# A change to a kernel

A Trainium2 kernel in raw Bass. Each change is traced through the code before it is run; then its result is given, and at the end why.

## The inputs

From the reference program:

~~~python
kernel_name = 'mk_conv_seq_d2_conv_nchw512_r2_78c13a'
~~~

The reference program's inputs, by name, type and shape:

~~~text
x: float32 [2, 256, 32, 32]
L0_conv_bn1_g: float32 [256]
L0_conv_bn1_b: float32 [256]
L0_conv_bn2_g: float32 [256]
L0_conv_bn2_b: float32 [256]
L0_conv_qw: float32 [8, 32, 32]
L0_conv_kw: float32 [8, 32, 32]
L0_conv_vw: float32 [8, 32, 32]
L0_conv_out_w: float32 [256, 256]
L0_conv_out_b: float32 [256]
L0_conv_off_dw_w: float32 [32, 1, 6, 6]
L0_conv_off_dw_b: float32 [32]
L0_conv_off_pw_w: float32 [2, 32]
L0_conv_cpb_w1: float32 [2, 64]
L0_conv_cpb_b1: float32 [64]
L0_conv_cpb_w2: float32 [64, 64]
L0_conv_cpb_b2: float32 [64]
L0_conv_cpb_w3: float32 [64, 1]
L0_conv_cpb_b3: float32 [1]
L0_conv_mlp_w1: float32 [1024, 256]
L0_conv_mlp_b1: float32 [1024]
L0_conv_mlp_w2: float32 [256, 1024]
L0_conv_mlp_b2: float32 [256]
L1_conv_W_qkv: float32 [256, 768]
L1_conv_b_qkv: float32 [768]
L1_conv_W_out: float32 [256, 256]
L1_conv_b_out: float32 [256]
~~~

## The kernel

This version passes the check below. Parts that the changes do not touch are left out, as marked.

~~~python
import concourse.bass as bass
from concourse import mybir
from contextlib import ExitStack
import numpy as np
P = 128
B, C, H, W = 2, 256, 32, 32
N = H * W
CT = C // P
T = B * CT
NH, D = 8, 32
G = B * NH
HP = P // D
KD = 8
J = KD * KD
FT = 4 * C // P
TAPS, STRIDE = 6, 4
PLANE = 35
CH = 64
HALF = N // 2
NK = N // P
BN_INV = 1.0 / float(np.sqrt(np.float32(1.0 + 1e-5)))
SCALE = D ** -0.5
CHUNKS, PAIRS = 8, 32
PIECE = 16
AHEADQ, AHEAD1 = 2, 8
HRING, H2RING, BURST, ZRING = 6, 12, 8, 3
Y_BANK = (0, 1, 4, 5, 0, 1, 4, 5)
PARTS_S = [0, 0, 1, 1, 0, 2]
PARTS_W = [0, 1, 0, 1, 2, 0]
NR = len(PARTS_S)
KROWS = 32 + 16 + NR + 3
Q_STACK, K_STACK = [0, 0, 1], [0, 1, 0]
ROWS = D * len(Q_STACK)
HEADS3, PRING, AHEAD_MAX = 3, 6, 14
TURN_LAG, PARTS = 2, 4
QUARTER = N // 4
PE_TAPS = 16
SHORT = (1, 4, 6)
QJ = J // 4
SLOTS = G * NK
VEC = {}
_at = 0
for _n, _w in [("bn1_g", 2), ("bn1_b", 2), ("bn2_g", 2), ("bn2_b", 2), ("out_b", 2), ("mlp_b2", 2), ("b_out", 2),
               ("mlp_b1", 8), ("dw_w", 36), ("dw_b", 1), ("cw1x", 1), ("cw1y", 1), ("cb1", 1), ("zero", 1), ("cb2", 1), ("cw3", 1), ("one_rows", 1), ("cb3", 1), ("pw", 2),
               ("bq", 2), ("bk", 2), ("bv", 2), ("px", 1), ("py", 8)]:
    VEC[_n] = (_at, _w)
    _at += _w
NVEC = _at
def build(nc, d, out):
    fp32, bf16, fp16, fp32r = mybir.dt.float32, mybir.dt.bfloat16, mybir.dt.float16, mybir.dt.float32r
    i32 = mybir.dt.int32
    ALU, ACT, AX = mybir.AluOpType, mybir.ActivationFunctionType, mybir.AxisListType
    ctx = ExitStack()
    with ctx:
        def sb(name, shape, dt=fp32):
            return ctx.enter_context(nc.sbuf_tensor(name, shape, dt))
        def sem(name):
            return ctx.enter_context(nc.semaphore(name))
        def dram(name, shape, dt):
            return nc.dram_tensor(name, shape, dt, kind="Internal").ap()
# ... lines 61 to 69 left out
        X = sb("X", [P, T, N])
        XN = sb("XN", [P, T, N])
# ... lines 72 to 94 left out
        S = sb("S", [P, G, CHUNKS, W], bf16)
        raw = sb("raw", [P, 2, J // 2 * W], fp32r)
        U = [late[:, 3 * N + HALF * i:3 * N + HALF * (i + 1)] for i in range(2)]
# ... lines 98 to 106 left out
        with ExitStack() as first_half:
            BT, m1, m2 = (first_half.enter_context(nc.sbuf_tensor(name, shape, fp32)) for name, shape in (
                ("BT", [P, G, HALF]), ("m1", [P, CT, 4 * C]), ("m2", [P, FT, C])))
            ring = first_half.enter_context(nc.sbuf_tensor("ring", [P, 6, N], fp32))
        xs2 = sb("xs2", [P, T, CT, 2, HALF], fp32r)
        m1lo, m2lo = sb("m1lo", [P, CT, 4 * C], fp32r), sb("m2lo", [P, FT, C], fp32r)
        h1h, h1l = sb("h1h", [P, 4, HALF], fp32r), sb("h1l", [P, 4, HALF], fp32r)
        qk3 = sb("qk3", [P, 2, N], fp32r)
        m1hi, m2hi = (x[:, :, :].rearrange("p a b -> p (a b)") for x in (h1h, h1l))
        m1hi, m2hi = m1hi.rearrange("p (t n) -> p t n", t=CT), m2hi.rearrange("p (f n) -> p f n", f=FT)
        hid_hi, hid_lo = (x[:, :, :].rearrange("p a (c n) -> p (a c) n", n=HALF) for x in (qk3, raw))
        diag = big[:, 4:7, :].rearrange("p a b -> p (a b)")[:, 0:PE_TAPS * P].rearrange("p (i n) -> p i n", n=P)
# ... lines 119 to 129 left out
        ao = big[:, 2:6, :]
        hm = big[:, 6:10, :].rearrange("p a b -> p (a b)").rearrange("p (f n) -> p f n", f=FT)
        spt = [BT[:, 4 + a, 0:HALF // 2].bitcast(bf16) for a in range(3)]
        ps = ctx.enter_context(nc.psum_tensor("ps", [P, 8 * 512], fp32))
        def bank(i, n=1):
            return ps[:, 512 * i:512 * (i + n)]
        z2 = [bank(2 * i, 2) for i in range(ZRING)]
        V1 = bank(6)
        zb = bank(7)
        def v(name, i=0, n=1):
            a = VEC[name][0] + i
            return vec[:, a:a + n]
        ld_vec, ld_bd, ld_w1, ld_late, ld_w2 = (sem(x) for x in ("ld_vec", "ld_bd", "ld_w1", "ld_late", "ld_w2"))
        ld_x = [sem(f"ld_x{b}") for b in range(B)]
# ... lines 144 to 156 left out
        q_copied, qk_ready = sem("q_copied"), sem("qk_ready")
        raw_in, u_ready, v_ready1, z1_added, h1_ready, z2_ready, h2_ready, l3_done = (
            sem(x) for x in ("raw_in", "u_ready", "v_ready1", "z1_added", "h1_ready", "z2_ready", "h2_ready", "l3_done"))
        sf_ready, sf_out, fold_ready, fold_saved, neg_ready = (
            sem(x) for x in ("sf_ready", "sf_out", "fold_ready", "fold_saved", "neg_ready"))
# ... lines 162 to 165 left out
        y_ready, x1_ready, xn2_ready, hid_ready, hid_saved, x2_ready = (
            sem(x) for x in ("y_ready", "x1_ready", "xn2_ready", "hid_ready", "hid_saved", "x2_ready"))
        p_ready, f_hi, f_lo = (sem(x) for x in ("p_ready", "f_hi", "f_lo"))
        parts_out = [sem(f"parts_out{i}") for i in range(PARTS)]
        rec_done, qw_scaled, kv_cleared = sem("rec_done"), sem("qw_scaled"), sem("kv_cleared")
        vv_ready, vv_saved = sem("vv_ready"), sem("vv_saved")
        rT_in = [sem(f"rT_in{i}") for i in range(2)]
        st_in = [sem(f"st_in{i}") for i in range(HEADS3)]
        whi_ready, wlo_ready, xhi_ready, xlo_ready = (sem(x) for x in ("whi_ready", "wlo_ready", "xhi_ready", "xlo_ready"))
        hhi_ready, hlo_ready, out_added = (sem(x) for x in ("hhi_ready", "hlo_ready", "out_added"))
        added, sums_done, half_ready = sem("added"), sem("sums_done"), sem("half_ready")
        tr_ready, m_hi, m_lo, m_in, ones_ready, bo_ready, bo_saved = (
            sem(x) for x in ("tr_ready", "m_hi", "m_lo", "m_in", "ones_ready", "bo_ready", "bo_saved"))
        sc_ready, mx_ready, st_ready, pr_ready, pv_done, o_done = (
            sem(x) for x in ("sc_ready", "mx_ready", "st_ready", "pr_ready", "pv_done", "o_done"))
        fin_ready, fin_saved, stored = (sem(x) for x in ("fin_ready", "fin_saved", "stored"))
        V = big[:, 0:4, :].rearrange("p a b -> p (a b)").rearrange("p (n j d) -> p n j d", j=NK, n=G)
        rT = XN
        part = [[x[:, 2 * i + a, :].bitcast(fp32r) for a in range(2)] for x in (XN, big[:, 4:8, :]) for i in range(2)]
        QS = [h1h[:, 2 * i:2 * i + 2, :].rearrange("p a b -> p (a b)") for i in range(2)] + [qk3[:, 0, :]]
        KS = [h1l[:, 2 * i:2 * i + 2, :].rearrange("p a b -> p (a b)") for i in range(2)] + [qk3[:, 1, :]]
        PT = [big[:, 4 + i, :] for i in range(PRING)]
        PSUMS = [big[:, 11, :], BT[:, 14:16, :].rearrange("p a b -> p (a b)")]
        OT = [big[:, 10, QUARTER * i:QUARTER * (i + 1)] for i in range(2)]
        orec = [big[:, 10, QUARTER * i:QUARTER * (i + 1)] for i in (2, 3)]
        out_v = out.rearrange("b (c p) n -> p b c n", p=P)
        x_v = d["x"].rearrange("b (c p) n -> p b c n", p=P)
        TURN = NK + TURN_LAG
        def turning(x):
            return TURN <= x < TURN + SLOTS and (x - TURN) % NK == 0
        def turned(x):
            return min(max((x - TURN) // NK + 1, 0), G)
        def along_pair(x):
            if x < AHEAD_MAX:
                return (x + turned(x)) % 2
            s = x - AHEAD_MAX
            return (4 * (s // 2) + 2 * (s % 2) + turned(x)) % 3
        def turn_pair(n):
            x = TURN + NK * n
            return x % 2 if x < AHEAD_MAX else (2 * (x - AHEAD_MAX) + n - 1) % 3
        def across_pair(s):
            return (4 * (s // 2) + 2 * (s % 2) + turned(s + AHEAD_MAX) - 1) % 3
        def plane_rows(t, first, n, a):
            at = 9 * t + first // STRIDE + (1 + a) // STRIDE
            return qpad[:, (1 + a) % STRIDE, at:at + n, :]
        def three_columns(rows):
            return rows[:, :, 0:27].rearrange("p i (b j) -> p i b j", b=3)[:, :, :, 0:KD]
        def last_column(rows):
            return rows[:, :, 27:27 + KD]
        def tap_plane(tap):
            ky, kx = divmod(tap, TAPS)
            at = (26, 0, 9, 18)[kx % STRIDE] + kx // STRIDE
            return qpad[:, ky % STRIDE, ky // STRIDE:ky // STRIDE + T * 9, at:at + KD]
        block = ctx.enter_context(nc.Block())
        @block.sync
        def _(sp):
# ... lines 222 to 242 left out
            def load_raw(g):
                for x in range(2):
                    sp.dma_start(raw[CH * x:CH * (x + 1), :, :].bitcast(fp32), sf[g][:, N * x:N * (x + 1)].partition_broadcast(CH)).then_inc(raw_in, 16)
            def send(a):
                sp.wait_ge(sparts_ready, a + 1)
                sp.dma_start(s_d[a].rearrange("r (k n) -> k r n", k=4), spt[a]).then_inc(s_out[a], 16)
            def place(r):
                sp.dma_start(S[r:r + 113:16, :, :, :].rearrange("p g a b -> p g (a b)"), sv[PARTS_S[r]]).then_inc(s_in, 16)
# ... lines 251 to 268 left out
            sp.wait_ge(k_ready, 1)
            for dst, src, n in ((outw, "out_wT", CT), (m1, "m1T", CT), (m2, "m2T", FT), (wqkv, "wqkv", CT), (wout, "wout", CT)):
                sp.dma_start(dst[:, :, :], d[src].rearrange("(t p) n -> p t n", p=P)).then_inc(ld_late, 16)
            for g in range(1, G):
# ... lines 273 to 275 left out
            def send_parts(n):
                which, t = n % 2, n // 2
                dst = (q_d, k_d)[which]
                for a, ready in enumerate((f_hi, f_lo)):
                    sp.wait_ge(ready, n + 1)
                    sp.dma_start(dst[a, P * t:P * (t + 1), :], part[n % PARTS][a].bitcast(fp32)).then_inc(parts_out[n % PARTS], 16)
            def load_keys(n):
                i = n % HEADS3
                for r in range(len(Q_STACK)):
                    sp.dma_start(KS[i][D * r:D * (r + 1), :].bitcast(fp32), k_d[K_STACK[r], D * n:D * (n + 1), :]).then_inc(st_in[i], 16)
            def move_max(n):
                sp.wait_ge(m_lo, n + 1)
                for a in range(2):
                    sp.dma_start(QS[n % HEADS3][ROWS + a:ROWS + a + 1, :].rearrange("o (t q) -> o t q", q=P).bitcast(fp32),
                                 mparts[:, a, :].bitcast(fp32)).then_inc(m_in, 16)
            def place_head(n):
                sp.wait_ge(o_done, n + 1)
                row, t = D * (n % HP), n // HP
                for c in range(4):
                    sp.dma_start(rT[row:row + D, t, QUARTER * c:QUARTER * (c + 1)], OT[n % 2][D * c:D * (c + 1), :]).then_inc(rT_in[n % 2], 16)
# ... lines 296 to 324 left out
        def _(pool):
# ... lines 326 to 359 left out
            def split_weights(n):
                pool.wait_ge(whi_ready, 2 * n + 2)
                src, hi, lo = ((m1, m1hi, m1lo), (m2, m2hi, m2lo))[n // 2]
                src, hi, lo = (x[:, :, :].rearrange("p a b -> p (a b)")[:, N * (n % 2):N * (n % 2 + 1)] for x in (src, hi, lo))
                pool.tensor_tensor(lo, src, hi.bitcast(fp32), ALU.subtract).then_inc(wlo_ready, 1)
# ... lines 365 to 376 left out
            pool.wait_ge(ones_ready, 1)
            pool.wait_ge(out_added, T * FT)
            for i in range(HEADS3):
                pool.tensor_copy(KS[i][ROWS:ROWS + 2, :], ones[ROWS:ROWS + 2, 0:1].to_broadcast((2, N))).then_inc(ones_ready, 1)
            pool.wait_ge(ones_ready, 1 + HEADS3)
            for j in range(SLOTS // 2):
                pool.wait_ge(pr_ready, 2 * j + 2)
                if j >= 2:
# ... lines 385 to 387 left out
        def _(act):
# ... lines 389 to 416 left out
            def piece(p, d):
                half = HALF // 4 * (p % 2)
                return raw[:, d, :].bitcast(fp32).rearrange("p (k n) -> p k n", k=4)[:, :, half:half + HALF // 4]
            def first_sums(p):
                act.wait_ge(raw_in, 32 * (p // 2 + 1))
                if p >= 2:
                    act.wait_ge(h1_ready, PIECE * (p - 1))
                act.activation(U[p % 2][:, :].rearrange("p (k n) -> p k n", k=4), piece(p, 0), ACT.Identity,
                               scale=v("cw1x")).then_inc(u_ready, 1)
                act.activation(V2[p % 2][:, :].rearrange("p (k n) -> p k n", k=4), piece(p, 1), ACT.Identity,
                               scale=v("cw1y"), bias=v("cb1")).then_inc(u_ready, 1)
            def first_bounds(p):
                if p > 0:
                    act.wait_ge(h1_ready, PIECE * p - 1)
                act.activation(V1.rearrange("p (k n) -> p k n", k=4), piece(p, 1), ACT.Identity, scale=neg[:, 0:1],
                               bias=neg[:, 1:2]).then_inc(v_ready1, 1)
# ... lines 433 to 445 left out
                act.activation(vs[J * i:J * (i + 1), :, :, D * i:D * (i + 1)],
                               bank(5)[J * i:J * (i + 1), :].rearrange("p (t c o) -> p t c o", t=T, c=2)[:, :, :, D * i:D * (i + 1)],
                               ACT.Identity).then_inc(v_saved, 1)
            def relu2(m):
                act.activation(h2[m % H2RING], z2[m % ZRING], ACT.Relu, bias=v("cb2") if m % 2 else 0.0).then_inc(h2_ready, 1)
            for m in range(PAIRS * G):
                act.wait_ge(z2_ready, m + 1)
                if m >= H2RING:
                    act.wait_ge(l3_done, (m - H2RING) // BURST + 1)
                relu2(m)
                if m // PIECE + 1 < 2 * G:
                    if m % PIECE == 9:
                        first_sums(m // PIECE + 1)
                        first_bounds(m // PIECE + 1)
            act.wait_ge(ld_late, 16 * 5)
            act.wait_ge(l3_done, PAIRS * G // BURST)
            for u in range(G + 2):
                if 2 <= u < 10:
                    n = u - 2
                    src, dst = ((m1, m1hi), (m2, m2hi))[n // 4]
                    src, dst = (x[:, :, :].rearrange("p a b -> p (a b)")[:, HALF * (n % 4):HALF * (n % 4 + 1)] for x in (src, dst))
                    act.activation(dst, src, ACT.Identity).then_inc(whi_ready, 1)
                if u < G:
                    act.wait_ge(shifted, u + 1)
                    act.activation(prob[u % 4], prob[u % 4], ACT.Exp).then_inc(exped, 1)
                if u >= 2:
                    e = u - 2
                    t, i = e // 4, e % 4
                    act.wait_ge(aT_ready, e + 1)
                    if i == 0 and t >= 2:
                        act.wait_ge(o_ready, t - 1)
                    act.activation(att[t % 2][:, :, :, P * i:P * (i + 1)], bank(2 + e % 2).rearrange("p (h c q) -> p h c q", h=2, c=2),
                                   ACT.Identity).then_inc(aT_saved, 1)
                    if i == 1 and t >= 1:
                        act.wait_ge(o_ready, t)
                        act.activation(ao[:, t - 1, :], bank(4 + 2 * ((t - 1) % 2), 2), ACT.Identity).then_inc(o_saved, 1)
            act.wait_ge(o_ready, T)
            act.activation(ao[:, T - 1, :], bank(4 + 2 * ((T - 1) % 2), 2), ACT.Identity).then_inc(o_saved, 1)
            for n in range(T):
                for ct in range(CT):
                    b, hf = n // 2, n % 2
                    act.wait_ge(x1_ready, CT * n + ct + 1)
                    for dst, done in ((xs2[:, n, ct, 0, :], xhi_ready), (XN[:, CT * b + ct, HALF * hf:HALF * (hf + 1)], xn2_ready)):
                        act.activation(dst, X[:, CT * b + ct, HALF * hf:HALF * (hf + 1)],
                                       ACT.Identity, scale=sc[:, CT + ct:CT + ct + 1], bias=v("bn2_b", ct)).then_inc(done, 1)
            for i in range(T * FT):
                f = i % FT
                act.wait_ge(hid_ready, i + 1)
                if i >= 4:
                    act.wait_ge(out_added, i - 3)
                act.activation(hid_hi[:, i % 4, :], bank(i % 4), ACT.Gelu, bias=v("mlp_b1", f)).then_inc(hhi_ready, 1)
                act.activation(hm[:, f, :], bank(i % 4), ACT.Gelu, bias=v("mlp_b1", f)).then_inc(hid_saved, 1)
            def load_queries(n):
                i = n % HEADS3
                for r in range(len(Q_STACK)):
                    act.dma_start(QS[i][D * r:D * (r + 1), :].bitcast(fp32), q_d[Q_STACK[r], D * n:D * (n + 1), :]).then_inc(st_in[i], 16)
            def save_value(n):
                b, jt = n // NK, n % NK
                act.wait_ge(vv_ready, n + 1)
                act.activation(V[:, NH * b:NH * (b + 1), jt, :], bank(4 + n % 4)[:, 0:C].rearrange("p (n d) -> p n d", d=D),
                               ACT.Identity).then_inc(vv_saved, 1)
            act.wait_ge(qw_scaled, 2)
            for n in range(2 * T):
                which, t = n % 2, n // 2
                act.wait_ge(p_ready, n + 1)
                if n >= PARTS:
                    act.wait_ge(f_lo, n - PARTS + 1)
                    act.wait_ge(parts_out[n % PARTS], 32 * (n // PARTS))
                act.activation(part[n % PARTS][0], bank(2 * (n % 2), 2), ACT.Identity, bias=v(("bq", "bk")[which], t % CT)).then_inc(f_hi, 1)
                save_value(n)
                if n == 3:
                    act.wait_ge(parts_out[0], 32)
                    for h in range(HEADS3):
                        load_queries(h)
            def max_high(n):
                act.wait_ge(tr_ready, n + 1)
                if n >= 1:
                    act.wait_ge(m_in, 32 * n)
                act.activation(mparts[:, 0, :], bank(2 * turn_pair(n))[0:NK, 0:P], ACT.Identity).then_inc(m_hi, 1)
            for n in range(NK, 2 * NK):
                save_value(n)
            max_high(0)
            for s in range(SLOTS):
                if turning(s + AHEAD_MAX):
                    max_high(turned(s + AHEAD_MAX) - 1)
                act.wait_ge(st_ready, s + 1)
                if s >= PRING:
                    act.wait_ge(pv_done, s - PRING + 1)
                    act.wait_ge(added, (s - PRING) // 2 + 1)
                if s % 2 == 0:
                    act.activation(PT[s % PRING][:, 0:HALF], bank(2 * across_pair(s)), ACT.Exp).then_inc(half_ready, 1)
                    act.activation(PT[s % PRING][:, HALF:N], bank(2 * across_pair(s) + 1), ACT.Exp).then_inc(pr_ready, 1)
                else:
                    act.activation(PT[s % PRING], bank(2 * across_pair(s), 2), ACT.Exp).then_inc(pr_ready, 1)
                if s % NK == NK - 1 and HEADS3 <= s // NK + 3 < G:
                    load_queries(s // NK + 3)
        @block.vector
        def _(dve):
            chain = [0]
            def link(ins):
                chain[0] += 1
                ins.then_inc(dve_chain, 1)
                dve.wait_ge(dve_chain, chain[0])
# ... lines 549 to 618 left out
            def bound1(m):
                c, w, hf = m % PAIRS // 4, m % 4 // 2, m % 2
                shape = (P, 2, HALF // W, W)
                r5 = "p (w y c q) -> p w y c q"
                u, b = (x.rearrange(r5, w=2, y=2, c=4)[:, w, :, c % 4, :] for x in (U[m // PIECE % 2][:, :], V1))
                dve.tensor_tensor(h1[m % HRING].rearrange("p (y a b) -> p y a b", y=2, b=W), u.unsqueeze(2).to_broadcast(shape),
                                  b[:, :, HALF // W * hf:HALF // W * (hf + 1)].unsqueeze(3).to_broadcast(shape), ALU.max).then_inc(h1_ready, 1)
            def relu1(m):
                dve.wait_ge(z1_added, m // 2 + 1)
                dve.tensor_scalar(h1[m % HRING], h1[m % HRING], 0.0, None, ALU.max).then_inc(h1_ready, 1)
            def save_bias(g):
                dve.wait_ge(l3_done, PAIRS // BURST * (g + 1))
                dve.tensor_scalar(BT[:, g, :], zb, v("cb3"), None, ALU.add).then_inc(bias_saved, 1)
            dve.sem_inc(bias_saved, 1)
            dve.wait_ge(kv_ready, 1)
            for m in range(PAIRS * G + AHEAD1):
                if m < PAIRS * G:
                    if m % PIECE == 0:
                        dve.wait_ge(u_ready, 2 * m // PIECE + 1)
# ... lines 638 to 640 left out
                    else:
                        if m >= HRING:
                            dve.wait_ge(z2_ready, m - HRING + 1)
                        bound1(m)
                g = (m - AHEAD1 + 1) // PAIRS - 1
                if 0 <= g < G - 1 and (m - AHEAD1 + 1) % PAIRS == 0:
                    save_bias(g)
            shape = (P, NK, J)
            for u in range(G + 1):
# ... lines 650 to 664 left out
                if u < G:
# ... lines 666 to 668 left out
                    dve.tensor_tensor(prob[u % 4].rearrange("p (i j) -> p i j", j=J), sim,
                                      smax[u % 2][:, :].unsqueeze(2).to_broadcast(shape), ALU.subtract).then_inc(shifted, 1)
            def split_x(r):
                n, ct = r // CT, r % CT
                b, hf = n // 2, n % 2
                dve.wait_ge(xhi_ready, r + 1)
                dve.wait_ge(xn2_ready, r + 1)
                dve.tensor_tensor(xs2[:, n, ct, 1, :], XN[:, CT * b + ct, HALF * hf:HALF * (hf + 1)],
                                  xs2[:, n, ct, 0, :].bitcast(fp32), ALU.subtract).then_inc(xlo_ready, 1)
            for n in range(T):
                b, hf = n // 2, n % 2
                for ct in range(CT):
                    r = CT * n + ct
                    xs = X[:, CT * b + ct, HALF * hf:HALF * (hf + 1)]
                    dve.wait_ge(y_ready, r + 1)
                    dve.scalar_tensor_tensor(xs, bank(Y_BANK[r]), v("out_b", ct), xs, ALU.add, ALU.add).then_inc(x1_ready, 1)
                    if r > 0:
                        split_x(r - 1)
            split_x(CT * T - 1)
            def finish_mlp(n):
                b, hf = n // 2, n % 2
                for ct in range(CT):
                    xs = X[:, CT * b + ct, HALF * hf:HALF * (hf + 1)]
                    dve.wait_ge(out_added, FT * (n + 1))
                    dve.scalar_tensor_tensor(xs, bank(4 + (CT * n + ct) % 4), v("mlp_b2", ct), xs, ALU.add, ALU.add).then_inc(x2_ready, 1)
            for i in range(T * FT):
                dve.wait_ge(hhi_ready, i + 1)
                dve.wait_ge(hid_saved, i + 1)
                dve.tensor_tensor(hid_lo[:, i % 4, :], hm[:, i % FT, :], hid_hi[:, i % 4, :].bitcast(fp32), ALU.subtract).then_inc(hlo_ready, 1)
                if i % FT == 1 and i > FT:
                    finish_mlp(i // FT - 1)
            dve.wait_ge(bo_ready, 1)
            dve.tensor_tensor(bo[:, :], bank(5)[:, 0:CT], v("b_out", 0, CT), ALU.add).then_inc(bo_saved, 1)
            finish_mlp(T - 1)
            def maxes(x):
                n, it = x // NK, x % NK
                dve.wait_ge(sc_ready, x + 1)
                if it == 0 and n >= HEADS3:
                    dve.wait_ge(tr_ready, n - HEADS3 + 1)
                dve.tensor_reduce(amax[n % HEADS3][:, it:it + 1], bank(2 * along_pair(x), 2), AX.X, ALU.max, negate=True).then_inc(mx_ready, 1)
            def max_low(n):
                dve.wait_ge(m_hi, n + 1)
                dve.tensor_tensor(mparts[:, 1, :], bank(2 * turn_pair(n))[0:NK, 0:P], mparts[:, 0, :].bitcast(fp32),
                                  ALU.subtract).then_inc(m_lo, 1)
            def invert(n, c):
                if c == 0:
                    dve.wait_ge(pv_done, NK * (n + 1))
                    dve.wait_ge(sums_done, NK // 2 * (n + 1))
                w = QUARTER // 4
                dve.reciprocal(orec[n % 2][:, w * c:w * (c + 1)],
                               bank(6 + n % 2)[:, QUARTER + w * c:QUARTER + w * (c + 1)]).then_inc(rec_done, 1)
            def divide(n):
                dve.wait_ge(rec_done, 4 * (n + 1))
                if n >= 2:
                    dve.wait_ge(rT_in[n % 2], 64 * (n // 2))
                dve.tensor_tensor(OT[n % 2], bank(6 + n % 2)[:, 0:QUARTER], orec[n % 2], ALU.mult).then_inc(o_done, 1)
            dve.wait_ge(qw_scaled, 2)
            for n in range(2 * T):
                which, t = n % 2, n // 2
                i = n % PARTS
                dve.wait_ge(f_hi, n + 1)
                dve.scalar_tensor_tensor(part[i][1], bank(2 * (n % 2), 2), v(("bq", "bk")[which], t % CT), part[i][0].bitcast(fp32),
                                         ALU.add, ALU.subtract).then_inc(f_lo, 1)
            for x in range(SLOTS + AHEAD_MAX + NK + TURN_LAG):
                if turning(x):
                    max_low(turned(x) - 1)
                if x < SLOTS:
                    maxes(x)
                n, c = (x - AHEAD_MAX - NK - 4) // NK, (x - AHEAD_MAX - NK - 4) % NK
                if 0 <= n < G and c < 4:
                    invert(n, c)
                elif 0 <= n < G and c == 4:
                    divide(n)
            for n in range(2 * T):
                b, ct, hf = n // 4, n // 2 % 2, n % 2
                xs = X[:, CT * b + ct, HALF * hf:HALF * (hf + 1)]
                dve.wait_ge(fin_ready, n + 1)
                dve.scalar_tensor_tensor(xs, bank(n % 4), bo[:, ct:ct + 1], xs, ALU.add, ALU.add).then_inc(fin_saved, 1)
        @block.tensor
        def _(pe):
            pe.wait_ge(ld_vec, 64)
            pe.wait_ge(ld_w2, 16 * 3)
# ... lines 751 to 791 left out
            for k in range(NK):
                pe.wait_ge(ws_ready, k + 1)
                for t in range(T):
                    for h in range(HP):
                        g = HP * t + h
                        last = pe.matmul(ps[D * h:D * (h + 1), 512 + J * t:512 + J * (t + 1)],
                                         xnT[:, t, P * k + D * h:P * k + D * (h + 1)], wsm[:, k, J * g:J * (g + 1)],
                                         start=(k == 0 and t == 0), stop=(k == NK - 1), skip_group_check=True)
            last.then_inc(kv_ready, 1)
            pe.wait_ge(kv_saved, 1)
# ... lines 802 to 809 left out
            def offset(m):
                g, c, w, hf = m // PAIRS, m % PAIRS // 4, m % 4 // 2, m % 2
                rows = HALF // W
                for y in range(2):
                    for x in range(2):
                        pe.matmul(z2[m % ZRING][CH * y:CH * (y + 1), HALF * x:HALF * (x + 1)],
                                  wl1[CH * x:CH * x + KROWS, 2 * w + y, :],
                                  S[CH * x:CH * x + KROWS, g, c, rows * hf:rows * (hf + 1)].unsqueeze(2).to_broadcast((KROWS, rows, W)),
                                  start=True, stop=False, skip_group_check=True)
            def layer2(m):
                for y in range(2):
                    for x in range(2):
                        last = pe.matmul(z2[m % ZRING][CH * y:CH * (y + 1), HALF * x:HALF * (x + 1)], w2[CH * x:CH * (x + 1), :],
                                         h1[m % HRING][CH * x:CH * (x + 1), HALF * y:HALF * (y + 1)],
                                         start=(m % 2 == 1), stop=True, skip_group_check=True)
                last.then_inc(z2_ready, 1)
            def layer3(m):
                a = 31 - 2 * (m % PAIRS // 2)
                for k in range(4):
                    last = pe.matmul(zb[32 * k:32 * (k + 1), :], w3s[:, a:a + 32],
                                     h2[(m + k // 2) % H2RING][:, HALF * (k % 2):HALF * (k % 2 + 1)],
                                     start=(m % PAIRS == 0), stop=(m % PAIRS == PAIRS - 2))
                return last
# ... lines 833 to 848 left out
            for m in range(PAIRS * G + AHEADQ):
# ... lines 850 to 860 left out
                if n > 0 and n % BURST == 0:
                    if n % PAIRS == BURST:
                        pe.wait_ge(bias_saved, n // PAIRS + 1)
                    if n == PAIRS * G:
                        pe.wait_ge(h2_ready, n - 1)
# ... lines 866 to 869 left out
                    for i in range(n - BURST, n, 2):
                        last = layer3(i)
                    last.then_inc(l3_done, 1)
            def values(t):
                pe.wait_ge(aT_saved, 4 * (t + 1))
                if t == 1:
                    pe.wait_ge(bias_saved, G + 1)
                if t >= 2:
                    pe.wait_ge(o_saved, t - 1)
                for hf in range(2):
                    for c in range(2):
                        a = 512 * (4 + 2 * (t % 2) + hf)
                        last = pe.matmul(ps[2 * D * c:2 * D * (c + 1), a:a + HALF], vs[:, t, c, :], att[t % 2][:, hf, c, :],
                                         start=True, stop=True)
                last.then_inc(o_ready, 1)
            def project(r):
                n, ct = r // CT, r % CT
                b, hf = n // 2, n % 2
                if r == 0:
                    pe.wait_ge(ld_late, 16 * 5)
                if r < 2:
                    pe.wait_ge(shifted, G - 1 + r)
                elif r >= 4:
                    pe.wait_ge(x1_ready, r - 3)
                pe.wait_ge(o_saved, 3 if r in (2, 3) else CT * (b + 1))
                for kt in range(CT):
                    last = pe.matmul(bank(Y_BANK[r]), outw[:, kt, P * ct:P * (ct + 1)], ao[:, CT * b + kt, HALF * hf:HALF * (hf + 1)],
                                     start=(kt == 0), stop=(kt == CT - 1))
                last.then_inc(y_ready, 1)
            for u in range(G):
                if u + 2 < G:
                    sims(u + 2)
                if u % 4 == 0 and u > 0:
                    values(u // 4 - 1)
                pe.wait_ge(normed, u + 1)
# ... lines 905 to 914 left out
            THREE = ((0, 0), (0, 1), (1, 0))
            def hidden(i):
                n, f = i // FT, i % FT
                if f == 0:
                    pe.wait_ge(xhi_ready, CT * (n + 1))
                    pe.wait_ge(xlo_ready, CT * (n + 1))
                if i < 2:
                    pe.wait_ge(x1_ready, 5 + i)
                elif i < 4:
                    pe.wait_ge(aT_saved, G + i - 3)
                else:
                    pe.wait_ge(hid_saved, i - 3)
                for kt in range(CT):
                    for a, b in THREE:
                        last = pe.matmul(bank(i % 4), (m1hi, m1lo)[a][:, kt, P * f:P * (f + 1)], xs2[:, n, kt, b, :],
                                         start=(kt == 0 and a + b == 0), stop=(kt == CT - 1 and a == 1))
                last.then_inc(hid_ready, 1)
            def mlp_out(i):
                n, f = i // FT, i % FT
                if f == 0 and n >= 2:
                    pe.wait_ge(x2_ready, CT * (n - 1))
                elif f == 0:
                    pe.wait_ge(x1_ready, CT * T)
                pe.wait_ge(hhi_ready, i + 1)
                pe.wait_ge(hlo_ready, i + 1)
                for ct in range(CT):
                    for a, b in THREE:
                        last = pe.matmul(bank(4 + (CT * n + ct) % 4), (m2hi, m2lo)[a][:, f, P * ct:P * (ct + 1)],
                                         (hid_hi, hid_lo)[b][:, i % 4, :],
                                         start=(f == 0 and a + b == 0), stop=(f == FT - 1 and a == 1))
                last.then_inc(out_added, 1)
            pe.wait_ge(wlo_ready, 4)
            wv = wqkv[:, :, :].rearrange("p t (k n) -> p t k n", k=3)
            for i in range(T * FT + 2):
                if i < T * FT:
                    hidden(i)
                if i == T * FT:
                    pe.wait_ge(x2_ready, CT * (T - 1))
                    for ct in range(CT):
                        for kt in range(CT):
                            last = pe.matmul(bank(5)[:, ct:ct + 1], wout[:, kt, P * ct:P * (ct + 1)], v("bv", kt), start=(kt == 0), stop=(kt == CT - 1))
                    last.then_inc(bo_ready, 1)
                if i >= 2:
                    mlp_out(i - 2)
            def project3(n):
                which, t = n % 2, n // 2
                b, mt = t // CT, t % CT
                pe.wait_ge(x2_ready, CT * CT * (b + 1))
                if n >= 2:
                    pe.wait_ge(f_lo, n - 1)
                for hf in range(2):
                    for kt in range(CT):
                        last = pe.matmul(bank(2 * (n % 2) + hf), wv[:, kt, which, P * mt:P * (mt + 1)],
                                         X[:, CT * b + kt, HALF * hf:HALF * (hf + 1)], start=(kt == 0), stop=(kt == CT - 1))
                last.then_inc(p_ready, 1)
            def value(n):
                b, jt = n // NK, n % NK
                if n == 1:
                    pe.wait_ge(bo_saved, 1)
                elif n == 2:
                    pe.wait_ge(x2_ready, CT * T)
                elif n >= 4:
                    pe.wait_ge(vv_saved, n - 3)
                for kt in range(CT):
                    last = pe.matmul(bank(4 + n % 4)[:, 0:C], X[:, CT * b + kt, P * jt:P * (jt + 1)], wv[:, kt, 2, :],
                                     start=(kt == 0), stop=(kt == CT - 1))
                last.then_inc(vv_ready, 1)
            def along(x):
                n, it = x // NK, x % NK
                if it == 0:
                    pe.wait_ge(st_in[n % HEADS3], 96 * (n // HEADS3 + 1))
                if 2 <= x < AHEAD_MAX and not turning(x - 1):
                    pe.wait_ge(mx_ready, x if turning(x) else x - 1)
                elif 2 <= x < AHEAD_MAX:
                    pe.wait_ge(m_lo, 1)
                elif x < 2:
                    pass
                elif turning(x):
                    pe.wait_ge(mx_ready, x)
                elif x == AHEAD_MAX:
                    pe.wait_ge(mx_ready, x - 1)
                elif x % 2 == 0:
                    pe.wait_ge(pr_ready, x - AHEAD_MAX)
                for hf in range(2):
                    if x > AHEAD_MAX and x % 2 == 1:
                        pe.wait_ge((half_ready, pr_ready)[hf], ((x - AHEAD_MAX + 1) // 2, x - AHEAD_MAX)[hf])
                    last = pe.matmul(bank(2 * along_pair(x) + hf), QS[n % HEADS3][0:ROWS, P * it:P * (it + 1)],
                                     KS[n % HEADS3][0:ROWS, HALF * hf:HALF * (hf + 1)], start=True, stop=True)
                last.then_inc(sc_ready, 1)
            def turn(n):
                pe.wait_ge(mx_ready, NK * (n + 1))
                if n < G - 1:
                    pe.wait_ge(mx_ready, TURN + NK * n - 1)
                else:
                    pe.wait_ge(pr_ready, TURN + NK * n - AHEAD_MAX - 2)
                pe.transpose(bank(2 * turn_pair(n))[0:NK, 0:P], amax[n % HEADS3][:, :], ident[:, :]).then_inc(tr_ready, 1)
            def across(s):
                n, kt = s // NK, s % NK
                if kt == 0:
                    pe.wait_ge(m_in, 32 * (n + 1))
                x = s + AHEAD_MAX
                if turning(x):
                    pe.wait_ge(pr_ready, s)
                elif turning(x - 1):
                    pe.wait_ge(m_lo, turned(x))
                elif s == 0:
                    pe.wait_ge(mx_ready, AHEAD_MAX)
                elif s > 1 and x - 1 <= SLOTS:
                    pe.wait_ge(mx_ready, x - 1)
                elif s > 1:
                    pe.wait_ge(pr_ready, s - 2)
                for hf in range(2):
                    last = pe.matmul(bank(2 * across_pair(s) + hf), KS[n % HEADS3][0:ROWS + 2, P * kt:P * (kt + 1)],
                                     QS[n % HEADS3][0:ROWS + 2, HALF * hf:HALF * (hf + 1)], start=True, stop=True)
                last.then_inc(st_ready, 1)
            def weigh(s):
                n, kt = s // NK, s % NK
                if kt == 0 and n >= 2:
                    pe.wait_ge(o_done, n - 1)
                pe.wait_ge(pr_ready, s + 1)
                for c in range(4):
                    last = pe.matmul(bank(6 + n % 2)[D * c:D * (c + 1), 0:QUARTER], V[:, n, kt, :],
                                     PT[s % PRING][:, QUARTER * c:QUARTER * (c + 1)],
                                     start=(kt == 0), stop=(kt == NK - 1), skip_group_check=True)
                last.then_inc(pv_done, 1)
            def sums(j):
                n = j // (NK // 2)
                pe.wait_ge(added, j + 1)
                for c in range(4):
                    last = pe.matmul(bank(6 + n % 2)[D * c:D * (c + 1), QUARTER:2 * QUARTER], ones[:, :],
                                     PSUMS[j % 2][:, QUARTER * c:QUARTER * (c + 1)],
                                     start=False, stop=(j % (NK // 2) == NK // 2 - 1), skip_group_check=True)
                last.then_inc(sums_done, 1)
            pe.wait_ge(qw_scaled, 2)
            pe.wait_ge(hid_saved, T * FT)
            for n in range(2 * T):
                project3(n)
                value(n)
            pe.wait_ge(f_lo, 2 * T)
            for x in range(AHEAD_MAX):
                if x < NK:
                    value(NK + x)
                if turning(x):
                    turn(0)
                along(x)
            pe.wait_ge(vv_saved, 2 * NK)
            pe.wait_ge(ones_ready, 1 + HEADS3)
            for r in range(SLOTS // 2 + 2):
                for s in (2 * r, 2 * r + 1):
                    x = s + AHEAD_MAX
                    if turning(x):
                        turn(turned(x) - 1)
                    if s < SLOTS:
                        across(s)
                    if x < SLOTS:
                        along(x)
                if 0 < r <= SLOTS // 2:
                    weigh(2 * r - 2)
                    weigh(2 * r - 1)
                if r >= 2:
                    sums(r - 2)
            pe.wait_ge(mx_ready, SLOTS)
            pe.wait_ge(pr_ready, SLOTS)
            for n in range(2 * T):
                b, ct, hf = n // 4, n // 2 % 2, n % 2
                if n % 4 == 0:
                    for i in range(2):
                        pe.wait_ge(rT_in[i], 32 * NH * (b + 1))
                if n >= 4:
                    pe.wait_ge(fin_saved, n - 3)
                for kt in range(CT):
                    last = pe.matmul(bank(n % 4), wout[:, kt, P * ct:P * (ct + 1)], rT[:, CT * b + kt, HALF * hf:HALF * (hf + 1)],
                                     start=(kt == 0), stop=(kt == CT - 1))
                last.then_inc(fin_ready, 1)
def kernel(**inputs):
# ... lines 1090 to 1095 left out
    def col(x):
        return x.reshape(-1, P).T
    def rep(x, n):
        return _np.tile(x, (n, 1))
    bqkv = a[L1 + "b_qkv"].reshape(NH, 3, D)
    part = _np.arange(P)
    vecs = _np.concatenate([
# ... lines 1103 to 1124 left out
    arrays = {
        "x": a["x"].reshape(B, C, N), "vecs": vecs, "ident": _np.eye(P, dtype=_np.float32),
        "gridj": _np.stack([_np.stack([j % KD, j // KD])[r // G, QJ * k:QJ * (k + 1)] for k in range(4) for r in range(2 * G)]).astype(_np.float32),
        "gridq": _np.tile(gq, (P, 1)),
# ... lines 1129 to 1131 left out
        "out_wT": a[L0 + "out_w"].T, "m1T": a[L0 + "mlp_w1"].T, "m2T": a[L0 + "mlp_w2"].T,
        "wqkv": a[L1 + "W_qkv"].reshape(C, NH, 3, D).transpose(0, 2, 1, 3).reshape(C, 3 * C), "wout": a[L1 + "W_out"],
    }
    arrays = {k: _np.ascontiguousarray(v) for k, v in arrays.items()}
    nc = _bacc.Bacc("TRN2", target_bir_lowering=False, num_devices=1)
    d = {k: nc.dram_tensor("in_" + k, v.shape, _mybir.dt.from_np(v.dtype), kind="ExternalInput").ap() for k, v in arrays.items()}
    out = nc.dram_tensor("out", (B, C, N), _mybir.dt.float32, kind="ExternalOutput").ap()
    build(nc, d, out)
    r = _run(nc, [{"in_" + k: v for k, v in arrays.items()}], core_ids=[0])
    return _np.asarray(r.results[0]["out"]).reshape(B, C, H, W)
~~~

## The check

Each version is built for the chip and then run in the instruction-level simulator with its race detector on. The run must end, and the outputs must be finite and agree with the reference within bounds. A version can fail by a data race, a semaphore race, a deadlock, NaN or inf, wrong values, a read of memory that it has not written, or a refusal by the build. The simulator fills memory that was never written with NaN and refuses most reads of bytes that still belong to an earlier tile. The race detector takes semaphore waits and drains, with what follows from them, as order. Queue order serves between TensorE's matmuls and transposes, except in the row-tile case below; on another engine it does not order a compute instruction's write after an earlier compute instruction's read, whatever the distance. It also counts as data races, when nothing orders them, two engines on one PSUM bank and 32-partition quadrant, reads included; two matmuls from different row tiles of one tiling mode into one bank and quadrant; and two Pool instructions in which different Q7 cores both read or both write the same 16 partitions, the cores being counted from each operand's start partition. A wait on an engine's compute instruction covers its earlier compute instructions. Most reads of SBUF or PSUM bytes last written under another tensor's name are refused, padding included.

## Change 1, to the kernel above

~~~diff
--- before.py
+++ after.py
@@ -32,6 +32,7 @@
 Q_STACK, K_STACK = [0, 0, 1], [0, 1, 0]
 ROWS = D * len(Q_STACK)
 HEADS3, PRING, AHEAD_MAX = 3, 6, 14
+EARLY = 6
 TURN_LAG, PARTS = 2, 4
 QUARTER = N // 4
 PE_TAPS = 16
@@ -196,6 +197,8 @@
         def turned(x):
             return min(max((x - TURN) // NK + 1, 0), G)
         def along_pair(x):
+            if x < EARLY:
+                return 2
             if x < AHEAD_MAX:
                 return (x + turned(x)) % 2
             s = x - AHEAD_MAX
@@ -458,10 +461,10 @@
                         first_sums(m // PIECE + 1)
                         first_bounds(m // PIECE + 1)
             act.wait_ge(ld_late, 16 * 5)
-            act.wait_ge(l3_done, PAIRS * G // BURST)
             for u in range(G + 2):
                 if 2 <= u < 10:
                     n = u - 2
+                    act.wait_ge(l3_done, PAIRS * G // BURST)
                     src, dst = ((m1, m1hi), (m2, m2hi))[n // 4]
                     src, dst = (x[:, :, :].rearrange("p a b -> p (a b)")[:, HALF * (n % 4):HALF * (n % 4 + 1)] for x in (src, dst))
                     act.activation(dst, src, ACT.Identity).then_inc(whi_ready, 1)
@@ -481,15 +484,18 @@
                         act.activation(ao[:, t - 1, :], bank(4 + 2 * ((t - 1) % 2), 2), ACT.Identity).then_inc(o_saved, 1)
             act.wait_ge(o_ready, T)
             act.activation(ao[:, T - 1, :], bank(4 + 2 * ((T - 1) % 2), 2), ACT.Identity).then_inc(o_saved, 1)
-            for n in range(T):
+            def normed_x(n):
                 for ct in range(CT):
                     b, hf = n // 2, n % 2
                     act.wait_ge(x1_ready, CT * n + ct + 1)
                     for dst, done in ((xs2[:, n, ct, 0, :], xhi_ready), (XN[:, CT * b + ct, HALF * hf:HALF * (hf + 1)], xn2_ready)):
                         act.activation(dst, X[:, CT * b + ct, HALF * hf:HALF * (hf + 1)],
                                        ACT.Identity, scale=sc[:, CT + ct:CT + ct + 1], bias=v("bn2_b", ct)).then_inc(done, 1)
+            normed_x(0)
             for i in range(T * FT):
                 f = i % FT
+                if f == 2 and i // FT < T - 1:
+                    normed_x(i // FT + 1)
                 act.wait_ge(hid_ready, i + 1)
                 if i >= 4:
                     act.wait_ge(out_added, i - 3)
@@ -502,7 +508,7 @@
             def save_value(n):
                 b, jt = n // NK, n % NK
                 act.wait_ge(vv_ready, n + 1)
-                act.activation(V[:, NH * b:NH * (b + 1), jt, :], bank(4 + n % 4)[:, 0:C].rearrange("p (n d) -> p n d", d=D),
+                act.activation(V[:, NH * b:NH * (b + 1), jt, :], bank(6 + n % 2)[:, 0:C].rearrange("p (n d) -> p n d", d=D),
                                ACT.Identity).then_inc(vv_saved, 1)
             act.wait_ge(qw_scaled, 2)
             for n in range(2 * T):
@@ -682,9 +688,8 @@
                     xs = X[:, CT * b + ct, HALF * hf:HALF * (hf + 1)]
                     dve.wait_ge(y_ready, r + 1)
                     dve.scalar_tensor_tensor(xs, bank(Y_BANK[r]), v("out_b", ct), xs, ALU.add, ALU.add).then_inc(x1_ready, 1)
-                    if r > 0:
-                        split_x(r - 1)
-            split_x(CT * T - 1)
+                    if r in (2, 3):
+                        split_x(r - 2)
             def finish_mlp(n):
                 b, hf = n // 2, n % 2
                 for ct in range(CT):
@@ -692,6 +697,9 @@
                     dve.wait_ge(out_added, FT * (n + 1))
                     dve.scalar_tensor_tensor(xs, bank(4 + (CT * n + ct) % 4), v("mlp_b2", ct), xs, ALU.add, ALU.add).then_inc(x2_ready, 1)
             for i in range(T * FT):
+                if i % FT == 3 and i // FT < T - 1:
+                    for ct in range(CT):
+                        split_x(CT * (i // FT + 1) + ct)
                 dve.wait_ge(hhi_ready, i + 1)
                 dve.wait_ge(hid_saved, i + 1)
                 dve.tensor_tensor(hid_lo[:, i % 4, :], hm[:, i % FT, :], hid_hi[:, i % 4, :].bitcast(fp32), ALU.subtract).then_inc(hlo_ready, 1)
@@ -726,13 +734,16 @@
             for n in range(2 * T):
                 which, t = n % 2, n // 2
                 i = n % PARTS
+                for x in range(2 * (n - 2 * T) + EARLY, 2 * (n - 2 * T) + EARLY + 2):
+                    if x >= 0:
+                        maxes(x)
                 dve.wait_ge(f_hi, n + 1)
                 dve.scalar_tensor_tensor(part[i][1], bank(2 * (n % 2), 2), v(("bq", "bk")[which], t % CT), part[i][0].bitcast(fp32),
                                          ALU.add, ALU.subtract).then_inc(f_lo, 1)
             for x in range(SLOTS + AHEAD_MAX + NK + TURN_LAG):
                 if turning(x):
                     max_low(turned(x) - 1)
-                if x < SLOTS:
+                if EARLY <= x < SLOTS:
                     maxes(x)
                 n, c = (x - AHEAD_MAX - NK - 4) // NK, (x - AHEAD_MAX - NK - 4) % NK
                 if 0 <= n < G and c < 4:
@@ -962,33 +973,41 @@
                 pe.wait_ge(x2_ready, CT * CT * (b + 1))
                 if n >= 2:
                     pe.wait_ge(f_lo, n - 1)
+                early = 2 * (n - 2 * T) + EARLY
                 for hf in range(2):
                     for kt in range(CT):
                         last = pe.matmul(bank(2 * (n % 2) + hf), wv[:, kt, which, P * mt:P * (mt + 1)],
                                          X[:, CT * b + kt, HALF * hf:HALF * (hf + 1)], start=(kt == 0), stop=(kt == CT - 1))
+                    if hf == 0 and early >= 0:
+                        along(early)
                 last.then_inc(p_ready, 1)
+                value(n)
+                if early >= 0:
+                    along(early + 1)
             def value(n):
                 b, jt = n // NK, n % NK
-                if n == 1:
-                    pe.wait_ge(bo_saved, 1)
-                elif n == 2:
+                if n == 0:
                     pe.wait_ge(x2_ready, CT * T)
-                elif n >= 4:
-                    pe.wait_ge(vv_saved, n - 3)
+                elif n >= 2:
+                    pe.wait_ge(vv_saved, n - 1)
                 for kt in range(CT):
-                    last = pe.matmul(bank(4 + n % 4)[:, 0:C], X[:, CT * b + kt, P * jt:P * (jt + 1)], wv[:, kt, 2, :],
+                    last = pe.matmul(bank(6 + n % 2)[:, 0:C], X[:, CT * b + kt, P * jt:P * (jt + 1)], wv[:, kt, 2, :],
                                      start=(kt == 0), stop=(kt == CT - 1))
                 last.then_inc(vv_ready, 1)
             def along(x):
                 n, it = x // NK, x % NK
                 if it == 0:
                     pe.wait_ge(st_in[n % HEADS3], 96 * (n // HEADS3 + 1))
-                if 2 <= x < AHEAD_MAX and not turning(x - 1):
+                if x == 0:
+                    pe.wait_ge(bo_saved, 1)
+                elif x < EARLY:
+                    pe.wait_ge(mx_ready, x)
+                elif x < EARLY + 2:
+                    pe.wait_ge(f_lo, 2 * T - (x == EARLY))
+                elif x < AHEAD_MAX and not turning(x - 1):
                     pe.wait_ge(mx_ready, x if turning(x) else x - 1)
-                elif 2 <= x < AHEAD_MAX:
+                elif x < AHEAD_MAX:
                     pe.wait_ge(m_lo, 1)
-                elif x < 2:
-                    pass
                 elif turning(x):
                     pe.wait_ge(mx_ready, x)
                 elif x == AHEAD_MAX:
@@ -1049,11 +1068,8 @@
             pe.wait_ge(hid_saved, T * FT)
             for n in range(2 * T):
                 project3(n)
-                value(n)
-            pe.wait_ge(f_lo, 2 * T)
-            for x in range(AHEAD_MAX):
-                if x < NK:
-                    value(NK + x)
+            for x in range(EARLY, AHEAD_MAX):
+                value(NK + x - EARLY)
                 if turning(x):
                     turn(0)
                 along(x)
~~~

### Trace

1. Hunks in order.
 - `EARLY = 6` is new. `along_pair(x)` returns 2 (banks 4, 5) for x < 6.
 - ACT: `wait_ge(l3_done, 64)` moves from before the `u` loop into its `2 <= u < 10` branch.
 - ACT: `normed_x` replaces the up-front loop. Part 0 runs before the MLP and part n+1 at f == 2; it writes `xs2`, `XN` and increments `xhi_ready`, `xn2_ready`.
 - ACT: `save_value` reads bank 6 + n%2 instead of 4 + n%4.
 - DVE: `split_x` 0, 1 run at r = 2, 3; the rest run at i = 3, 11, 19.
 - DVE: `maxes` 0..5 move into the projection loop, and the later loop starts them at 6.
 - PE: `project3` now calls `along(early)`, `value(n)` and `along(early + 1)`; `value` and `along` get new waits.
 - PE: the last loop becomes `range(EARLY, AHEAD_MAX)` with `value(NK + x - EARLY)`.

2. Moved `l3_done` wait. At u = 0, 1 ACT only runs Exp in place on `prob[u]`, after `wait_ge(shifted, u + 1)`, so DVE has already written those bytes. The copies to `m1hi`/`m2hi`, aliases of `h1h`/`h1l`, start at u = 2 behind the moved wait. Where `prob` is placed is left out, but ACT overwrites nothing that DVE has not just written.

3. `normed_x` and `split_x` counts. ACT issues n = 0 first, then n = 1, 2, 3 at i = 2, 10, 18, so `xhi_ready` reaches 8. `split_x` covers 0, 1, then 2, 3 at i = 3, 4, 5 at i = 11, and 6, 7 at i = 19.
 `hidden(8)` needs `xhi_ready` 4 and `xlo_ready` 4. ACT reaches i = 2 on `hid_ready` 2 and DVE reaches i = 3 on `hhi_ready` 3, both fed by hidden 0..2 and none of them needing `hidden(8)`. No cycle forms.
 Could `finish_mlp(0)` overwrite X under `normed_x(0)`? It waits `out_added` 8, which follows `hidden(0)`'s `xlo_ready` 2, and `split_x` waited on `xn2_ready`. Part 1 is ordered the same way by `out_added` 16.

4. Value banks. `value(0)` waits `x2_ready` 8, so `finish_mlp(3)` has left banks 6 and 7. `value(1)` follows on PE. `value(n)` for n >= 2 waits `vv_saved` n - 1, that is `save_value(n - 2)`, the last reader of its bank. The two-deep ring is sound.

5. Early `along`. `early = 2n - 10`: n = 5 gives along 0, 1; n = 6 gives 2, 3; n = 7 gives 4, 5.
 Banks 4, 5 were last read by `finish_mlp(2)` and by the `bo` add (bank 5). `along(0)` waits `bo_saved` 1, issued on DVE after `finish_mlp(2)`, and `value(0)` has already waited `x2_ready` 8. Along x = 1..5 waits `mx_ready` x, so the preceding max has read the banks.
 `last` inside `along` is local, so `p_ready` is still incremented by the second-half projection matmul.

6. Can the projection loop lock up? At n = 5 DVE runs `maxes(0)`, `maxes(1)` before `f_lo` 6. PE needs only `f_lo` 4 to enter `project3(5)`; along(1) needs `mx_ready` 1 and `value(5)` needs `vv_saved` 4. Neither needs `f_lo` 6. `project3(6)` needs `f_lo` 5, `project3(7)` needs `f_lo` 6 and along(4) needs `mx_ready` 4; all are produced earlier.
 `along(0)` also needs `st_in[0]` 96. ACT sends queries at n == 3 after `parts_out[0]` 32. Where SP calls `load_keys` is left out, so that half is not decided here.

7. Along 6 and 7 use pairs 0 and 1. `f_lo` 7 covers project 6 (banks 0, 1), and `f_lo` 8 covers project 7 (banks 2, 3). DVE waited `f_hi` before each, so ACT's reads are covered too. Along 8 waits `mx_ready` 7, along 9 waits 8.

8. The tail loop by hand. NK = 8, so TURN = 10 and `turning(10)` is true.
 - x = 6: `value(8)`, along(6).
 - x = 7, 8, 9: `value(9)`, `value(10)`, `value(11)`, with along 7, 8, 9.
 - x = 10: `value(12)`, `turn(0)` after `mx_ready` 9, then along(10) after `mx_ready` 10.
 - x = 11: `value(13)`, then along(11). Since `turning(10)` holds, it takes `elif x < AHEAD_MAX: pe.wait_ge(m_lo, 1)`.
 `value(14)` and `value(15)` come only at x = 12 and 13, behind that wait.

9. Who raises `m_lo` to 1? DVE's `max_low(0)` at x = 10, behind `dve.wait_ge(m_hi, 1)`. Who raises `m_hi`? ACT's `max_high(0)`. The printed ACT order, not in the diff, is `for n in range(NK, 2 * NK): save_value(n)` and only then `max_high(0)`.
 `save_value(14)` begins with `act.wait_ge(vv_ready, 15)`, which needs `value(14)` on PE.
 So PE in along(11) waits for `m_lo` 1, DVE in `max_low(0)` waits for `m_hi` 1, and ACT in `save_value(14)` waits for `vv_ready` 15, which PE would produce after along(11). That is a closed cycle.

10. Does the earlier code show the same cycle? Its loop issued `value(NK + x)` for x = 0..7, so `value(15)` preceded x = 10 and ACT reached `max_high(0)`. The change shifted the values six places later, past the turn. ACT starts its waits only in program order, so `max_high(0)` cannot pass a blocked `save_value(14)`.

11. The rest. `across(0)` waits `mx_ready` 14 and `weigh` follows `vv_saved` 16, which would cover banks 4 to 7, but neither is reached.

12. Weighing: earlier phases show no unordered access in the printed lines, and the three-engine cycle at x = 11 holds on every schedule. The forecast is a hang with PE, DVE and ACT waiting on each other; unseen SP lines could only add an earlier fault.

Verdict before the run: it deadlocks (chance of passing: 3 in 100).

### Result

The version deadlocked.

~~~text
DeadlockException: Deadlock detected!
simulate(): machine quiescent with 57 timeline(s) still parked — deadlock:
  core 0 I-12744: parked on SemWait { wait: SyncWait { sync_type: semaphore, id: 208, ant_name: Some("m_lo"), wait_mode: sem_ge_imm, wait_value: Some(1), wait_reg: None }, receive_overhead_ns: 29 }
  core 0 I-1315: parked on SemWait { wait: SyncWait { sync_type: semaphore, id: 216, ant_name: Some("pr_ready"), wait_mode: sem_ge_imm, wait_value: Some(2), wait_reg: None }, receive_overhead_ns: 35 }
[cut]
~~~

## Trying a fix

Step 9 found this fault: I-12744, parked on `m_lo` 1, is PE in `along(11)`. The parked `pr_ready` 2 is Pool's downstream wait. The printed ACT loop must run `max_high(0)` right after `save_value(12)`, whose value precedes `turn(0)`; this keeps the interleaved values on PE.

~~~diff
--- before.py
+++ after.py
@@ -530,6 +530,7 @@
                 act.activation(mparts[:, 0, :], bank(2 * turn_pair(n))[0:NK, 0:P], ACT.Identity).then_inc(m_hi, 1)
             for n in range(NK, 2 * NK):
+                if n == NK + TURN - EARLY + 1:
+                    max_high(0)
                 save_value(n)
-            max_high(0)
             for s in range(SLOTS):
                 if turning(s + AHEAD_MAX):
~~~

ACT takes the turned maxima at n = 13. `value(12)`, `turn(0)` and `mx_ready` 9 need no later save, so `m_hi` 1 and `m_lo` 1 follow and `along(11)` proceeds. Bank 0 stays unwritten until `m_lo` 1; values use banks 6 and 7. `across(1)` finds banks 4 and 5 covered by `mx_ready` 14. The main risk is a fault the deadlock hid in later phases or left-out SP lines. Chance of passing: 88 in 100.

The patched version passed the check.

The pass confirms that moving `max_high(0)` ends the deadlock; the patched version was not run on a chip. It cures the fault and adds no wait, though ACT's saves 13 to 15 now follow `tr_ready` 1.

"must run `max_high(0)` right after `save_value(12)`" is too strong: just after `save_value(13)` also breaks the ring, as would issuing both `value(14)` and `value(15)` before `along(11)`. `value(14)` alone would not do with the old ACT order, because `save_value(15)` also stands before `max_high(0)`. "is PE in `along(11)`" is only likely, since `move_max(0)` waits for the same value.

## Why change 1 failed

A signal that an engine waits for, or one that its producer must itself wait for first, may not stand, in its own producer's program order, behind a wait for work that the first engine issues only after its wait. The order of the printed PE, DVE and ACT lines decides this. Before the change, `value(15)` was issued at x = 7, ahead of the turn, which protected the same ACT order.

A chip would hang too (not run): the ring is in the instruction streams, and the Trainium skill's page on debugging hangs lists an unsatisfiable set of semaphore waits as a usual cause.

The trace in hindsight. The forecast was right, by the true cause. Step 9 decided it, with step 8's table of which `value` is issued at which x.

Step 6 left open where SP calls `load_keys`, and step 2 where `prob` is placed. The patched version leaves both as they are and passes, so neither stalled or failed its simulator run. The trace named no second fault, and the run showed none.

To carry over. When a change moves producers later past a wait on one engine, read the consumer engine's unchanged order as well: list what it must finish before it raises the signal that the first engine waits for, directly or through another engine.
